# Selective-scan block, attention block and gated state over eight batches

A Trainium2 kernel in raw Bass, and a series of changes to it. Each change is traced through the code, then its result is given.

The kernel runs eight batches of 512 tokens by 256 features, first through a normalised selective-scan block with a gated state, then through attention with a second gate. Each stage is a Python generator that yields steps, and the steps are placed on five instruction queues: SP for transfers, and Scalar, Vector, GpSimd and PE for compute. Every compute step that is marked raises its queue's semaphore by 1, and every transfer raises an `Arrival` semaphore by 16. A step carries a list of such marks, and `emit` turns them into `eng.wait_ge(s, v)` before the instruction. SBUF tiles and PSUM banks pass through `Ring` objects, which hand each buffer on together with the marks of its last user.

## The inputs

The reference program's inputs, by name, type and shape:

~~~text
L0_attn_a_x: float32 [8, 512, 256]
L0_attn_a_ln1_g: float32 [256]
L0_attn_a_ln1_b: float32 [256]
L0_attn_a_ln2_g: float32 [256]
L0_attn_a_ln2_b: float32 [256]
L0_attn_a_rms_w: float32 [256]
L0_attn_a_in_proj_w: float32 [256, 512]
L0_attn_a_conv_w: float32 [256, 4]
L0_attn_a_conv_b: float32 [256]
L0_attn_a_x_proj_w: float32 [256, 96]
L0_attn_a_dt_proj_w: float32 [64, 256]
L0_attn_a_dt_proj_b: float32 [256]
L0_attn_a_A_log: float32 [256, 16]
L0_attn_a_D_param: float32 [256]
L0_attn_a_out_proj_w: float32 [256, 256]
L0_attn_a_ffn_w1: float32 [256, 1024]
L0_attn_a_ffn_b1: float32 [1024]
L0_attn_a_ffn_w2: float32 [1024, 256]
L0_attn_a_ffn_b2: float32 [256]
L0_attn_b_w_att_val: float32 [16, 16, 16]
L0_attn_b_wv_w: float32 [256, 256]
L0_attn_b_wv_b: float32 [256]
L0_attn_b_out_w: float32 [256, 256]
L0_attn_b_out_b: float32 [256]
L0_ffn_wf: float32 [256, 256]
L0_ffn_uf: float32 [256, 256]
L0_ffn_bf: float32 [256]
L0_ffn_wi: float32 [256, 256]
L0_ffn_ui: float32 [256, 256]
L0_ffn_bi: float32 [256]
L0_ffn_wc: float32 [256, 256]
L0_ffn_uc: float32 [256, 256]
L0_ffn_bc: float32 [256]
L0_ffn_wo: float32 [256, 256]
L0_ffn_uo: float32 [256, 256]
L0_ffn_bo: float32 [256]
L0_ffn_in_c: float32 [256]
~~~

## The kernel

This version passes the check below. Parts that the changes do not touch are left out, as marked.

~~~python
import numpy as np
import concourse.bass as bass
from concourse import mybir
from contextlib import ExitStack
F32 = mybir.dt.float32
BF16 = mybir.dt.bfloat16
ALU = mybir.AluOpType
ACT = mybir.ActivationFunctionType
AXIS = mybir.AxisListType
P = 128
D = 256
NB, L = 8, 512
NT = L // P
NF = D // P
NS = 16
SG = 4
EB = P // SG
NJ = D // EB
TAPS = 4
RANK = 64
HID = 4 * D
NH, HD = 16, 16
HU = NH // 2
VW = 32
EPS = 1e-5
VEC = {}
# ... lines 27 to 29 left out
NVEC = sum(w for _, w in VEC.values())
ROWS = ["ln1_g", "ln1_b", "ffn_b2", "bo"]
ATT_ROWS = ["wv_b", "out_b"]
OPS = {
# ... lines 34 to 41 left out
def marks(after):
    for mark in after:
        if isinstance(mark, list):
            yield from marks(mark)
        elif mark is not None:
            yield mark
def op(name, *operands, **modes):
    return name, operands, modes
def size(ap):
    return int(np.prod(ap.shape[1:]))
# ... lines 52 to 67 left out
    def __init__(self, queue, issues, after, sem, by):
        self.queue, self.issues, self.after, self.sem, self.by = queue, issues, after, sem, by
    def start(self):
        return max([self.queue.free] + [Queue.due.get(m, 0.0) for m in marks(self.after)])
# ... lines 72 to 96 left out
    def __init__(self, sem, slow=1.0, least=0.0):
        self.sem, self.count, self.passed, self.steps, self.least = sem, 0, {}, [], least
        self.free, self.slow = 0.0, slow
    def waits(self, after):
        need = {}
        for mark in marks(after):
            s, v = mark
            if v > self.passed.get(s, 0):
                need[s] = max(need.get(s, 0), v)
        return list(need.items())
    def do(self, issue, *after):
        return Step(self, [issue], after, self, 1)
    def quiet(self, issue, *after):
        return Step(self, [issue], after, None, 0)
    def group(self, issues, *after):
        return Step(self, issues, after, self, 1)
    def emit(self, eng):
        for need, issue, sem, by in self.steps:
            for s, v in need:
                eng.wait_ge(s, v)
            name, operands, modes = issue
            ins = OPS[name](eng)(*operands, **modes)
            if sem is not None:
                ins.then_inc(sem, by)
class Arrival:
    issued, free = 0.0, 0.0
    def __init__(self, sem):
        self.sem, self.count = sem, 0
    def load(self, queue, out, in_, *after):
        return Step(queue, [op("dma_start", out, in_)], after, self, 16)
class Ring:
    def __init__(self, items):
        self.items = [(x, None) for x in items]
    def take(self):
        return self.items.pop(0)
    def give(self, item, *marks):
        self.items.append((item, list(marks)))
WAIT = "wait"
def grab(ring):
    while not ring.items:
        yield WAIT
    return ring.take()
def until(there):
    while not there():
        yield WAIT
class Stream:
    def __init__(self, steps):
        self.steps, self.step, self.over, self.handicap = steps, WAIT, False, 0.0
    def go(self, mark=None):
        try:
            self.step = self.steps.send(mark)
        except StopIteration:
            self.over = True
# ... lines 150 to 168 left out
def build(nc, t_in, out):
    ctx = ExitStack()
    with ctx:
        sem = lambda name: ctx.enter_context(nc.semaphore(name))
# ... lines 173 to 176 left out
        ARENA = 53180
        arena = ctx.enter_context(nc.sbuf_tensor("arena", [P, ARENA], F32))
# ... lines 179 to 193 left out
        psum = ctx.enter_context(nc.psum_tensor("psum", [P, 8, L], F32))
        bank = lambda i: psum[:, i, :]
        dram = lambda name, shape, dt: nc.dram_tensor(name, shape, dt, kind="Internal").ap()
# ... lines 197 to 244 left out
        NSLOT = 6
# ... lines 246 to 306 left out
        def start_state(*after):
            z = pool.do(op("memset", c_state, 0.0), *after).now()
            for f in range(NF):
                z = pool.do(op("tensor_scalar", c_state[:, f, :], c_state[:, f, :], col("in_c", f), None, ALU.add), z, small_ready).now()
            return z
        def normalise(src, dst, ready, which, free=None):
            st, m, r = stats[which], mv[which], rstd[which]
            for t in range(NT):
                a = yield dve.do(op("bn_stats", st[:, t, :], src[:, t, :]), ready)
            for t in range(NT):
                b_ = yield dve.do(op("bn_aggr", m[:, t, :], st[:, t, :]), a)
            c = yield dve.do(op("tensor_scalar", r.unsqueeze(2), m[:, :, 1:2], EPS, None, ALU.add), b_)
            c = yield pool.do(op("tensor_tensor", r, r, neg_half, ALU.pow), c, minus_half)
            for t in range(NT):
                d_ = yield dve.do(op("tensor_scalar", dst[:, t, :], src[:, t, :], m[:, t, 0:1], r[:, t:t + 1],
                                                           ALU.subtract, ALU.mult), c, free)
            return d_
        def turn(src, f, ready, to, free):
            return pe.group([op("transpose", to[:, t * P:(t + 1) * P], src[:, t, f * P:(f + 1) * P], ident)
                             for t in range(NT)], ready, free, small_ready)
        def product(outs, *after):
            for o, terms in outs:
                for k, (l, r) in enumerate(terms):
                    issue = op("matmul", o, l, r, start=k == 0, stop=k == len(terms) - 1)
                    done = yield (pe.do if k == len(terms) - 1 else pe.quiet)(issue, *after)
            return done
        def halves(v):
            return v.rearrange("p (u d) -> p u d", u=2)
        def token_halves():
            return [slice(0, 2), slice(2, 4)]
        def token_product(ps, tiles, lhsT, rhs, *after):
            return product([(halves(ps)[:, t - tiles.start, :], [(lhsT[:, k, t * P:(t + 1) * P], rhs[:, k, :]) for k in range(NF)])
                            for t in range(tiles.start, tiles.stop)], *after)
# ... lines 340 to 385 left out
        zeros = pool.do(op("memset", c_state, 0.0)).now()
        cleared = [act.do(op("activation", x, c_state[:, 0, :], ACT.Copy), zeros).now() for x, _ in banks1.items]
        banks1.items = [(x, [m]) for (x, _), m in zip(banks1.items, cleared)]
        state = {"c": start_state(cleared), "sent": []}
        bc_sent, bc_in = [arrive(f"bc_out{i}") for i in range(2)], [arrive(f"bc_in{i}") for i in range(2)]
        dd_sent, dd_in = arrive("dd_out"), [arrive(f"dd_in{i}") for i in range(NSLOT)]
        x_sent = [arrive(f"x_sent{i}") for i in range(2)]
        xwo_sent = [arrive(f"xwo_sent{i}") for i in range(2)]
        S = {"xc": {}, "sz": {}, "xh": {}, "xb2": {}, "dd": {}, "bc": {}, "y_free": [None] * NF, "scans": 0, "yT": {}, "du": {}, "fed": [], "scanned": [], "z": {}, "xi": {}, "convs": 0, "dd_read": {},
             "bc_read": {}, "xi_free": None, "dbc_free": None, "dd_out_free": None, "xc_free": [None, None],
             "sz_free": [None, None], "xh_free": [None, None], "ddb_free": [None] * NSLOT, "bcb_free": [None, None],
             "x_sent": {}, "bc_src": {}, "dd_src": {}, "bcb_freed": [-1, -1],
             "dd_loads": 0, "dd_used": 0, "backs": 0, "back_loads": 0, "outs": 0, "x_back_free": None, "xh_read": {}, "xh_back_free": None, "gates": 0}
        xh_sent = [arrive(f"xh_sent{i}") for i in range(4)]
        back_in = arrive("back_in")
        def back_loads():
            for b in range(NB):
                yield from until(lambda: b in S["xh"] and S["backs"] == b)
                yield back_in.load(sp, x_back, t_in["x"][b].rearrange("(t p) d -> p t d", p=P), S["x_back_free"])
                S["x_back"] = yield back_in.load(sp, xh_back, xh_dram[b % 4].rearrange("t p d -> p t d"), S["xh"][b], S["xh_back_free"])
                S["xh_read"][b] = S["x_back"]
                S["back_loads"] = b + 1
        def x_fetches():
            for b in range(1, NB):
                yield from until(lambda: b - 1 in S["xh"])
                x_loads[b] = yield load_x(b, S["xh"][b - 1])
        def mamba_front(b):
            i = b % 2
            yield from until(lambda: b in x_loads)
            x_ok = x_loads[b]
            xn_ok = yield from normalise(x_front, x_front, x_ok, 0)
            h, f2 = yield from grab(tmp)
            h0_ok = yield from normalise(x_front, tok(h), xn_ok, 0, f2)
            hg_ok = yield pool.do(op("tensor_tensor", tok(h), tok(h), over_tiles(row("ln1_g")), ALU.mult), h0_ok, small_ready)
            h_ok = yield pool.do(op("tensor_tensor", tok(h), tok(h), over_tiles(row("ln1_b")), ALU.add), hg_ok)
            xh_ok = yield pool.do(op("tensor_tensor", x_front, x_front, tok(h), ALU.add), h_ok)
            S["xh"][b] = yield xh_sent[b % 4].load(sp, xh_dram[b % 4].rearrange("t p d -> p t d"), x_front, xh_ok, S["xh_read"].get(b - 4))
            mT, f3 = yield from grab(tmp)
            for t in range(NT):
                q = yield dve.do(op("tensor_tensor_reduce", out=tok(mT)[:, t, :], in0=tok(h)[:, t, :], in1=tok(h)[:, t, :],
                                    scale=1.0, scalar=0.0, op0=ALU.mult, op1=ALU.add,
                                    accum_out=rstd[0][:, t:t + 1]), h_ok, f3)
            q = yield dve.do(op("tensor_scalar", rstd[0], rstd[0], 1.0 / D, EPS, ALU.mult, ALU.add), q)
            q = yield pool.do(op("tensor_tensor", rstd[0], rstd[0], neg_half, ALU.pow), q)
            for t in range(NT):
                m_ok = yield dve.do(op("tensor_scalar", tok(h)[:, t, :], tok(h)[:, t, :], rstd[0][:, t:t + 1], None, ALU.mult),
                                    q, xh_ok)
            for f in range(NF):
                ps, pf = yield from grab(banks1)
                turned = yield turn(tok(h), f, m_ok, ps, pf)
                mT_ok = yield act.do(op("activation", feat(mT)[:, f, :], ps, ACT.Copy, scale=col("rms_w", f)), turned, q)
                banks1.give(ps, mT_ok)
            tmp.give(h, turned)
            for part in range(2):
                if part == 0:
                    yield from until(lambda: S["convs"] >= b)
                else:
                    yield from until(lambda: S["outs"] >= b - 1)
                for f in range(NF):
                    ps, pf = yield from grab(banks1)
                    mm = yield from product([(ps, [(w_in[:, k, part * D + f * P:part * D + (f + 1) * P], feat(mT)[:, k, :])
                                                   for k in range(NF)])], mT_ok, pf, mamba_ready)
                    if part == 0:
                        xi_ok = ok = yield act.do(op("activation", xi_pad[:, f, TAPS - 1:], ps, ACT.Copy), mm, S["xi_free"], zero_pad)
                    else:
                        z_ok = ok = yield act.do(op("activation", sz[i][:, f, :], ps, ACT.Copy, scale=0.5), mm, S["sz_free"][i])
                    banks1.give(ps, ok)
            tmp.give(mT, mm)
            S["z"][b], S["xi"][b] = z_ok, xi_ok
        def mamba_middle(b):
# ... lines 456 to 466 left out
            S["convs"] = b + 1
            th, tz = dd_out[:, :, 0, :], dd_out[:, :, 1, :]
            th_ok = yield act.do(op("activation", th, feat(cv), ACT.Tanh), c_ok, S["dd_out_free"])
            tz_ok = yield act.do(op("activation", tz, sz[i], ACT.Tanh), z_ok, S["dd_out_free"])
            xc_ok = yield dve.do(op("scalar_tensor_tensor", xc[i], th, 1.0, feat(cv), ALU.add, ALU.mult), th_ok, S["xc_free"][i])
            tmp_middle.give(cv, xc_ok)
            S["sz"][b] = yield dve.do(op("scalar_tensor_tensor", sz[i], tz, 1.0, sz[i], ALU.add, ALU.mult), tz_ok)
            ps, pf = yield from grab(banks1)
            nr = RANK + 2 * NS
            mm = yield from product([(ps[0:nr, :], [(w_xp[:, k, :], xc[i][:, k, :]) for k in range(NF)])], xc_ok, pf)
            dbc_ok = yield act.do(op("activation", dbc[0:nr, :], ps[0:nr, :], ACT.Copy), mm, S["dbc_free"])
            banks1.give(ps, dbc_ok)
            sent = yield bc_sent[i].load(sp, bc_dram[i], dbc[RANK:nr, :], dbc_ok, S["bc_read"].get(b - 2))
            src = bc_dram[i].rearrange("(c s q g) t -> s q c g t", c=2, s=SG, q=2)
            S["bc_src"][b] = (src, sent)
            v, fv = yield from grab(tmp_middle)
            for f in range(NF):
                ps, pf = yield from grab(banks1)
                mm = yield from product([(ps, [(w_dt[0:RANK, f * P:(f + 1) * P], dbc[0:RANK, :])])], dbc_ok, pf)
                v_ok = yield act.do(op("activation", feat(v)[:, f, :], ps, ACT.Identity, bias=col("dt_b", f)), mm, fv)
                banks1.give(ps, v_ok)
            S["dbc_free"] = [mm, sent]
            u, fu = yield from grab(tmp_middle)
            ln, w_ = dd_out[:, :, 0, :], dd_out[:, :, 1, :]
            a_ok = yield dve.do(op("scalar_tensor_tensor", u, v, -1.0, v, ALU.mult, ALU.min), v_ok, fu)
            u_ok = yield act.do(op("activation", u, u, ACT.Exp), a_ok)
            w_ok = yield dve.do(op("tensor_scalar", w_, feat(u), 1.0, -1.0, ALU.add, ALU.add), u_ok, S["sz"][b])
            ln_ok = yield act.do(op("activation", ln, feat(u), ACT.Ln, bias=1.0), u_ok, xc_ok)
            r_ok = yield dve.do(op("tensor_tensor", w_, feat(u), w_, ALU.subtract), w_ok)
            s_ok = yield dve.do(op("tensor_tensor", ln, ln, w_, ALU.add), r_ok, ln_ok)
            d_ok = yield dve.do(op("scalar_tensor_tensor", ln, feat(v), 0.0, ln, ALU.max, ALU.add), s_ok)
            tmp_middle.give(u, r_ok, ln_ok)
            tmp_middle.give(v, d_ok)
            S["du"][b] = du_ok = yield pool.do(op("tensor_tensor", dd_out[:, :, 1, :], dd_out[:, :, 0, :], xc[i], ALU.mult), d_ok)
            sent = yield dd_sent.load(sp, dd_dram[i].rearrange("(f p) c t -> p f c t", p=P), dd_out, d_ok, du_ok, S["dd_read"].get(b - 2))
            S["dd_out_free"] = sent
            S["dd_src"][b] = sent
        def bc_spread():
            for b in range(NB):
                for q in range(2):
                    yield from until(lambda: b in S["bc_src"] and S["bcb_freed"][q] == b - 1)
                    src, sent = S["bc_src"][b]
                    for s in range(SG):
                        got = yield bc_in[q].load(sp, bcb[q][s * EB:(s + 1) * EB], src[s, q].partition_broadcast(EB), sent,
                                                  S["bcb_free"][q])
                    S["bc"][b, q] = got
                    S["bc_read"].setdefault(b, []).append(got)
        def dd_spread():
            for n in range(NB * NJ):
                b, j, place = n // NJ, n % NJ, n % NSLOT
                yield from until(lambda: n < S["dd_used"] + NSLOT and b in S["dd_src"])
                for s in range(SG):
                    got = yield dd_in[place].load(sp, ddb[s * EB:(s + 1) * EB, place, :, :],
                                                  dd_dram[b % 2][j * EB:(j + 1) * EB], S["dd_src"][b], S["ddb_free"][place])
                S["dd"][b, j] = got
                S["dd_read"].setdefault(b, []).append(got)
        def scan_feed(b):
            for f in range(NF):
                for q in range(2):
                    for jj in range(NJ // NF):
                        j = f * (NJ // NF) + jj
                        place = (b * NJ + j) % NSLOT
                        yield from until(lambda: (b, j) in S["dd"] and (b, q) in S["bc"])
                        hb, fh = yield from grab(hb_ring)
                        bx_ok = yield pool.do(op("tensor_tensor", hb, ddb[:, place, 1:2, :].to_broadcast([P, 2, L]),
                                                 bcb[q][:, 0, :, :], ALU.mult), S["dd"][b, j], S["bc"][b, q], fh)
                        dA, fa = yield from grab(dA_ring)
                        for g in range(2):
# ... lines 535 to 537 left out
                        if q == 1:
                            S["ddb_free"][place] = [dA_ok, bx_ok]
                            S["dd_used"] += 1
                        S["fed"].append((dA, dA_ok, hb, bx_ok))
        def mamba_scan(b):
            i = b % 2
            for f in range(NF):
                for q in range(2):
                    held = []
                    for jj in range(NJ // NF):
                        yield from until(lambda: S["fed"])
                        dA, dA_ok, hb, bx_ok = S["fed"].pop(0)
                        for g in range(2):
                            h_ok = yield dve.do(op("tensor_tensor_scan", hb[:, g, :], dA[:, g, :], hb[:, g, :], 0.0,
                                                   ALU.mult, ALU.add), dA_ok, bx_ok)
                        dA_ring.give(dA, h_ok)
                        hc_ok = yield dve.do(op("tensor_tensor", hb, hb, bcb[q][:, 1, :, :], ALU.mult), h_ok)
                        held.append((hb, hc_ok))
                    if f == NF - 1:
                        S["bcb_free"][q], S["bcb_freed"][q] = hc_ok, b
                    S["scanned"].append((b, f, q, held))
        def mamba_sum(b):
            i = b % 2
            for f in range(NF):
                for q in range(2):
                    yield from until(lambda: S["scanned"])
                    _, _, _, held = S["scanned"].pop(0)
                    y_ok = yield pe.group([op("matmul", y_banks[f][jj * EB:(jj + 1) * EB, :], sel, hb[:, g, :],
                                              start=(q == 0 and g == 0), stop=(q == 1 and g == 1))
                                           for g in range(2) for jj, (hb, _) in enumerate(held)],
                                          [m for _, m in held], S["y_free"][f], small_ready)
                    for hb, _ in held:
                        hb_ring.give(hb, y_ok)
                a = yield dve.do(op("scalar_tensor_tensor", xc[i][:, f, :], xc[i][:, f, :], col("D", f), y_banks[f],
                                    ALU.mult, ALU.add), y_ok, S["du"][b])
                S["y_free"][f] = a
                S["yT"][b] = yield dve.do(op("tensor_tensor", xc[i][:, f, :], xc[i][:, f, :], sz[i][:, f, :], ALU.mult), a)
            S["sz_free"][i] = S["yT"][b]
            S["scans"] = b + 1
        def mamba_back(b):
# ... lines 578 to 580 left out
            for tiles in token_halves():
                ps, pf = yield from grab(banks1)
                mm = yield from token_product(ps, tiles, xc[i], w_out, S["yT"][b], pf)
                x1_ok = yield dve.do(op("tensor_tensor", xh_back[:, tiles, :], halves(ps), xh_back[:, tiles, :], ALU.add), mm, loaded)
                banks1.give(ps, x1_ok)
            S["xc_free"][i] = mm
            S["outs"] = b + 1
            h2, f2 = yield from grab(tmp_back)
            h2_ok = yield from normalise(xh_back, tok(h2), x1_ok, 1, f2)
            xb2_ok = yield pool.do(op("tensor_tensor", x_back, x_back, over_tiles(row("ffn_b2")), ALU.add), loaded)
            s_ok = yield pool.do(op("tensor_tensor", x_back, x_back, xh_back, ALU.add), x1_ok, xb2_ok)
# ... lines 592 to 606 left out
            def second(c, r_ok):
                for t in range(NT):
                    done = yield (pe.do if t == NT - 1 else pe.quiet)(
                        op("matmul", halves(acc[t // 2][0])[:, t % 2, :], feat(r)[:, c % 2, t * P:(t + 1) * P], w2[:, c, :],
                           start=(c == 0 and t % 2 == 0), stop=(c == nh - 1), skip_group_check=True), r_ok, acc[0][1], acc[1][1])
                r_free[c % 2] = done
# ... lines 613 to 630 left out
        def fronts():
            for b in range(NB):
                yield from mamba_front(b)
        def middles():
            for b in range(NB):
                yield from until(lambda: b in S["z"])
                yield from mamba_middle(b)
        def feeds():
            for b in range(NB):
                yield from scan_feed(b)
        def scans():
            for b in range(NB):
                yield from mamba_scan(b)
        def sums():
            for b in range(NB):
                yield from mamba_sum(b)
        def backs():
            for b in range(NB):
                yield from until(lambda: S["scans"] > b)
                yield from mamba_back(b)
                yield from until(lambda: S["backs"] > b)
        def gates():
            for b in range(NB):
                yield from until(lambda: b in S["x_sent"])
                def give(mark):
                    S["backs"], S["x_back_free"] = b + 1, [mark, S["x_sent"][b]]
                yield from gate_step(b, x_back, S["x_new"], give, banks1, tmp_gate, state, xwo_sent, xwo_dram[0])
                S["gates"] = b + 1
        def final_state(banks, *after):
            for tiles in token_halves():
                ps, pf = yield from grab(banks)
                mm = yield from token_product(ps, tiles, c_state, uo, state["c"], pf)
                done = yield dve.do(op("tensor_tensor", cuo[:, tiles, :], halves(ps),
                                       row("bo").unsqueeze(1).to_broadcast([P, 2, D]), ALU.add), mm, *after)
                banks.give(ps, done)
            state["cuo"], state["c_read"] = done, mm
        def first_final_state():
            yield from until(lambda: S["gates"] == NB and early)
            yield from final_state(banks1, early)
        qk_rows = {"q": [0, 0, 1, 1, 0, 2], "k": [0, 1, 0, 1, 2, 0]}
        nrow = 6 * HD
        NU = 2 * NB
        x2_in, xwo_in = [arrive(f"x2_in{i}") for i in range(2)], [arrive(f"xwo_in{i}") for i in range(2)]
        part_sent = [arrive(f"part_sent{i}") for i in range(2)]
        qk_in = [arrive(f"qk_in{i}") for i in range(3)]
        nm_sent, nm_in = arrive("max_sent"), [arrive(f"max_in{i}") for i in range(3)]
        x3_sent = [arrive(f"x3_sent{i}") for i in range(2)]
        xwo2_sent = [arrive(f"xwo2_sent{i}") for i in range(2)]
        first_sent = state["sent"]
        early = []
        everything = []
        T = {"x2": {}, "x2_free": [early] * 3, "parts_free": [early, early], "v": {}, "v_free": [early] * 2,
             "qk_free": [early] * 3, "qk": {}, "part": {}, "part_read": {}, "nm": {}, "nm_free": everything,
             "nm_read": {}, "ot_free": [everything] * 2, "on_free": everything, "oT_free": everything, "mx_free": [everything] * 2,
             "x3": {}, "x_sent": {}, "rden_free": everything, "x_loaded": {}, "ready": {}, "out_loaded": {},
             "v_used": 0, "scored": [], "shifted": [], "weights": [], "ots": [], "exps": 0, "gates": 0, "ends": 0}
        def counts(queues, arrivals):
            return [(x.sem, x.count) for x in queues] + [(a.sem, a.count) for a in arrivals]
        def prepare():
            yield from until(lambda: S["scans"] == NB)
            early.extend(counts([act, dve, pool, pe], [*x_in, *xh_sent, dd_sent, *dd_in, *bc_sent, *bc_in]))
            T["y_banks"] = list(early)
            yield w_att.load(sp, w_v, kn(t_in["w_v"]), early)
            yield w_att.load(sp, att_rows, t_in["att_rows"].partition_broadcast(P), early)
            yield w_att.load(sp, w_o, kn(t_in["w_o"]), early)
            T["ready"]["w"] = yield w_att.load(sp, w_q, t_in["w_q"].rearrange("p (f m) -> p f m", f=NF), early)
            for i in range(2):
                v_set = yield pool.do(op("memset", v_sb[i], 0.0), early)
                T["ready"]["v"] = yield pool.do(op("memset", v_sb[i][:, :, :, HD:HD + 1], 1.0), v_set)
            for i in range(3):
                T["ready"]["ones"] = yield dve.do(op("memset", kp[i][nrow:nrow + 3], 1.0), early)
        def x2_fetches(first, last):
            yield from until(lambda: early)
            for b in range(first, last):
                xs, fs = yield from grab(x_ring)
                xw, fw = yield from grab(x_ring)
                xs_ok = yield x2_in[b % 2].load(sp, tok(xs), x_dram[0][b].rearrange("t p d -> p t d"), fs, early, S["x_sent"][b])
                xw_ok = yield xwo_in[b % 2].load(sp, tok(xw), xwo_dram[0][b].rearrange("t p d -> p t d"), fw, early, first_sent[b])
                T["x_loaded"][b] = xs, xs_ok, xw, xw_ok
        weave(fronts(), backs(), dd_spread(), gates(), feeds(), scans(), sums(), middles(),
              x2_fetches(0, 2), first_final_state(), bc_spread(), x_fetches(), back_loads(), prepare())
        everything.extend(counts([act, dve, pool, pe], [*x_sent, *xwo_sent]))
        state["sent"] = []
        cuo_ok = state["cuo"]
        att_ready, v_set, k_ones = T["ready"]["w"], T["ready"]["v"], T["ready"]["ones"]
        max_banks, st_banks, pv_banks, banks2 = (Ring([]) for _ in range(4))
        max_banks.items = [(x, T["y_banks"]) for x in y_banks]
        banks2.items, st_banks.items, pv_banks.items = banks1.items[0:3], banks1.items[3:5], banks1.items[5:6]
        p_ring.items = [(x, everything) for x, _ in p_ring.items]
        tmp2.items = [(x, early) for x, _ in tmp2.items]
        tmp3.items = [(x, everything) for x, _ in tmp3.items]
        def second_start():
            z = yield pool.do(op("memset", c_state, 0.0), state["c_read"])
            for f in range(NF):
                z = yield pool.do(op("tensor_scalar", c_state[:, f, :], c_state[:, f, :], col("in_c", f), None, ALU.add), z)
            state["c"], T["started"] = z, True
        def attend_front(b):
            i, i3 = b % 2, b % 3
            yield from until(lambda: b in T["x_loaded"])
            xs, xs_ok, xw, xw_ok = T["x_loaded"][b]
            a = yield pool.do(op("tensor_tensor", tok(xw), tok(xw), cuo, ALU.add), xw_ok, cuo_ok)
            a = yield act.do(op("activation", xw, xw, ACT.Tanh), a)
            x2_ok = yield pool.do(op("tensor_tensor", x2[i3], tok(xs), tok(xw), ALU.add), a, xs_ok, T["x2_free"][i3])
            x_ring.give(xs, x2_ok)
            x_ring.give(xw, x2_ok)
            xa, fa = yield from grab(tmp2)
            xa_ok = yield from normalise(x2[i3], tok(xa), x2_ok, 0, fa)
            T["x2"][b] = yield pool.do(op("tensor_tensor", x2[i3], x2[i3], over_tiles(att_rows[:, 1, :]), ALU.add), xa_ok, att_ready)
            xaT, fx = yield from grab(tmp2)
            for f in range(NF):
                ps, pf = yield from grab(banks2)
                turned = yield turn(tok(xa), f, xa_ok, ps, pf)
                k_ok = yield dve.do(op("tensor_copy", feat(xaT)[:, f, :], ps), turned, fx)
                banks2.give(ps, k_ok)
            tmp2.give(xa, turned)
            q, fq = yield from grab(tmp2)
            for f in range(NF):
                ps, pf = yield from grab(banks2)
                mm = yield from product([(ps, [(w_q[:, f, :], feat(xaT)[:, f, :])])], k_ok, pf, att_ready)
                q_ok = yield act.do(op("activation", feat(q)[:, f, :], ps, ACT.Copy), mm, fq)
                banks2.give(ps, q_ok)
            for tiles in token_halves():
                ps, pf = yield from grab(banks2)
                mm = yield from token_product(ps, tiles, feat(xaT), w_v, k_ok, pf)
                for t in range(tiles.start, tiles.stop):
                    v_ok = yield dve.do(op("tensor_tensor", v_sb[i][:, t, :, 0:HD],
                                           halves(ps)[:, t - tiles.start, :].rearrange("p (h e) -> p h e", e=HD),
                                           att_rows[:, 0, :].rearrange("p (h e) -> p h e", e=HD), ALU.add),
                                        mm, att_ready, v_set, T["v_free"][i])
                banks2.give(ps, v_ok)
            T["v"][b] = v_ok
            for n, (src, ok) in enumerate([(q, q_ok), (xaT, k_ok)]):
                pt = parts[n]
                r, fr = yield from grab(tmp2)
                a = yield dve.do(op("tensor_copy", pt[:, 0, :, :], feat(src)), ok, T["parts_free"][n])
                a = yield pool.do(op("tensor_tensor", feat(r), feat(src), pt[:, 0, :, :], ALU.subtract), a, fr)
                a = yield dve.do(op("tensor_copy", pt[:, 1, :, :], feat(r)), a)
                a = yield pool.do(op("tensor_tensor", pt[:, 2, :, :], feat(r), pt[:, 1, :, :], ALU.subtract), a)
                tmp2.give(r, a)
                tmp2.give(src, a, mm)
                sent = None
                for c in range(3):
                    sent = yield part_sent[i].load(sp, part_dram[i][n, c].rearrange("(f p) t -> p f t", p=P), pt[:, c], a, T["part_read"].get(b - 2))
                T["parts_free"][n] = sent
            T["part"][b] = sent
        def fetches():
            for u in range(NU):
                yield from until(lambda: u // 2 in T["part"] and u < T["exps"] + 3)
                b, f, s = u // 2, u % 2, u % 3
                for n, (name, dst) in enumerate([("q", qp[s]), ("k", kp[s])]):
                    for r, c in enumerate(qk_rows[name]):
                        got = yield qk_in[s].load(sp, dst[r * HD:(r + 1) * HD],
                                                  part_dram[b % 2][n, c, f * P:(f + 1) * P, :].rearrange("(h e) t -> e h t", e=HD),
                                                  T["part"][b], T["qk_free"][s])
                T["qk"][u] = got
                if f == 1:
                    T["part_read"][b] = [T["qk"][u - 1], got]
        def attend_scores(u):
            s = u % 3
            for h in range(HU):
                for t in range(NT):
                    ps, pf = yield from grab(max_banks)
                    mm = yield from product([(ps, [(qp[s][0:nrow, h, t * P:(t + 1) * P], kp[s][0:nrow, h, :])])], T["qk"][u], pf)
                    T["scored"].append((ps, mm))
        def attend_max(u):
            s, m = u % 3, mx[u % 2]
            for n in range(HU * NT):
                yield from until(lambda: T["scored"])
                ps, mm = T["scored"].pop(0)
                m_ok = yield dve.do(op("tensor_reduce", m[:, n:n + 1], ps, AXIS.X, ALU.max), mm, T["mx_free"][u % 2])
                max_banks.give(ps, m_ok)
            ps, pf = yield from grab(max_banks)
            n = HU * NT
            turned = yield pe.do(op("transpose", ps[0:n, 0:P], m, ident), m_ok, pf)
            T["mx_free"][u % 2] = turned
            a = yield dve.do(op("tensor_scalar", nm[0:n, :], ps[0:n, 0:P], -1.0, None, ALU.mult), turned, T["nm_free"])
            max_banks.give(ps, a)
            for c in range(3):
                a = yield dve.do(op("tensor_copy", nm_parts[0:n, c, :], nm[0:n, :]), a, T["nm_free"])
                if c < 2:
                    a = yield dve.do(op("tensor_tensor", nm[0:n, :], nm[0:n, :], nm_parts[0:n, c, :], ALU.subtract), a)
            sent = yield nm_sent.load(sp, max_dram[u % 2].rearrange("c r t -> r c t"), nm_parts[0:n], a, T["nm_read"].get(u - 2))
            T["nm_free"] = sent
            T["nm"][u] = yield nm_in[s].load(sp, qp[s][nrow:nrow + 3, :, :], max_dram[u % 2].rearrange("c (h r) t -> c h (r t)", h=HU), sent)
            T["nm_read"][u] = T["nm"][u]
        def attend_exp(u):
            s = u % 3
            for q in range(2):
                for kt in range(NT):
                    held = []
                    for h in range(q * 4, q * 4 + 4):
                        st, sf = yield from grab(st_banks)
                        mm = yield from product([(st, [(kp[s][0:nrow + 3, h, kt * P:(kt + 1) * P], qp[s][0:nrow + 3, h, :])])],
                                                T["nm"][u], T["qk"][u], k_ones, sf)
                        T["shifted"].append((st, mm))
            T["qk_free"][s] = mm
            T["exps"] = u + 1
        def attend_exp2(u):
            for n in range(2 * NT):
                held = []
                for _ in range(4):
                    yield from until(lambda: T["shifted"])
                    st, mm = T["shifted"].pop(0)
                    pt, pf = yield from grab(p_ring)
                    p_ok = yield act.do(op("activation", pt, st, ACT.Exp, scale=HD ** -0.5), mm, pf)
                    st_banks.give(st, p_ok)
                    held.append((pt, p_ok))
                T["weights"].append(held)
# ... lines 839 to 857 left out
        def attend_end(u):
# ... lines 859 to 877 left out
            T["on_free"] = turned
            oT_ok = yield act.do(op("activation", oT[:, f, :], ps, ACT.Copy), turned, T["oT_free"] if f == 0 else None)
            banks2.give(ps, oT_ok)
            if f == 0:
                T["oT_half"] = oT_ok
                return
            i3 = b % 3
            for tiles in token_halves():
                ps, pf = yield from grab(banks2)
                mm = yield from token_product(ps, tiles, oT, w_o, oT_ok, T["oT_half"], pf)
                x3_ok = yield dve.do(op("tensor_tensor", x2[i3][:, tiles, :], halves(ps), x2[i3][:, tiles, :], ALU.add), mm, T["x2"][b])
                banks2.give(ps, x3_ok)
            T["oT_free"] = mm
            T["x3"][b] = x3_ok
            T["x_sent"][b] = yield x3_sent[b % 2].load(sp, x_dram[1][b].rearrange("t p d -> p t d"), x2[i3], x3_ok)
        def second_gate(b):
            def give(mark):
                T["x2_free"][b % 3] = [mark, T["x_sent"][b]]
            yield from gate_step(b, x2[b % 3], T["x3"][b], give, banks2, tmp3, state, xwo2_sent, xwo_dram[1])
        def attend_fronts():
            for b in range(NB):
                yield from until(lambda: T["v_used"] >= b - 1 and T["gates"] >= b - 2)
                yield from attend_front(b)
        def attend_all_scores():
            for u in range(NU):
                yield from until(lambda: u in T["qk"])
                yield from attend_scores(u)
        def attend_maxes():
            for u in range(NU):
                yield from attend_max(u)
        def attend_exps():
            for u in range(NU):
                yield from until(lambda: u in T["nm"])
                yield from attend_exp(u)
        def attend_exps2():
            for u in range(NU):
                yield from attend_exp2(u)
        def attend_all_values():
            for u in range(NU):
                yield from until(lambda: T["ends"] >= u - 1)
                yield from attend_values(u)
        def attend_ends():
            for u in range(NU):
                yield from until(lambda: T["ots"])
                yield from attend_end(u)
                T["ends"] = u + 1
        def second_gates():
            for b in range(NB):
                yield from until(lambda: b in T["x3"] and "started" in T)
                yield from second_gate(b)
                T["gates"] = b + 1
        out_sent = [arrive(f"out_sent{i}") for i in range(2)]
        out_in = [arrive(f"out_in{i}") for i in range(NB)]
        def out_fetches():
            yield from until(lambda: T["ends"] == NU)
            over = counts([act, dve, pool, pe], [*part_sent, *qk_in, *nm_in])
            for b in range(NB):
                yield from until(lambda: len(state["sent"]) > b)
                yield out_in[b].load(sp, out_x[b], x_dram[1][b].rearrange("t p d -> p t d"), over, T["x_sent"][b])
                T["out_loaded"][b] = yield out_in[b].load(sp, out_xwo[b], xwo_dram[1][b].rearrange("t p d -> p t d"), over,
                                                          state["sent"][b])
        def out_step(b):
            loaded = T["out_loaded"][b]
            a = yield (pool if b % 3 == 2 else dve).do(op("tensor_tensor", out_xwo[b], out_xwo[b], cuo, ALU.add), loaded, state["cuo"])
            a = yield act.do(op("activation", out_xwo[b], out_xwo[b], ACT.Tanh), a)
            a = yield dve.do(op("tensor_tensor", out_x[b], out_x[b], out_xwo[b], ALU.add), a)
            yield out_sent[b % 2].load(sp, out[b].rearrange("(t p) d -> p t d", p=P), out_x[b], a)
# ... lines 945 to 951 left out
        def _(e):
            sp.emit(e)
            for s, v in sp.waits(finals):
                e.wait_ge(s, v)
        @block.scalar
        def _(e):
            act.emit(e)
        @block.vector
        def _(e):
            dve.emit(e)
        @block.gpsimd
        def _(e):
            pool.emit(e)
        @block.tensor
        def _(e):
            pe.emit(e)
def kernel(**inputs):
# ... lines 969 to 986 left out
    sel = np.tile(np.eye(EB, dtype=np.float32), (SG, 1))
# ... lines 988 to 997 left out
    for name, v in arrays.items():
        feed[f"{name}_dram"] = np.ascontiguousarray(v)
        t_in[name] = nc.dram_tensor(f"{name}_dram", v.shape, F32, kind="ExternalInput").ap()
    out = nc.dram_tensor("out_dram", (NB, L, D), F32, kind="ExternalOutput").ap()
# ... lines 1002 to 1005 left out
~~~

## The check

Each version is built for the chip and then run in the instruction-level simulator with its race detector on. The run must end, and the outputs must be finite and agree with the reference within bounds. A version can fail by a data race (a PSUM bank conflict among them), a semaphore race, a deadlock, NaN or inf, wrong values, a read of memory that it has not written, or a refusal by the build. The simulator fills memory that was never written with NaN and refuses most reads of bytes that still belong to an earlier tile.

## Change 1, to the kernel above

~~~diff
--- before.py
+++ after.py
@@ -416,8 +416,9 @@
             xn_ok = yield from normalise(x_front, x_front, x_ok, 0)
             h, f2 = yield from grab(tmp)
             h0_ok = yield from normalise(x_front, tok(h), xn_ok, 0, f2)
-            hg_ok = yield pool.do(op("tensor_tensor", tok(h), tok(h), over_tiles(row("ln1_g")), ALU.mult), h0_ok, small_ready)
-            h_ok = yield pool.do(op("tensor_tensor", tok(h), tok(h), over_tiles(row("ln1_b")), ALU.add), hg_ok)
+            front_engine = dve if b == 0 else pool
+            hg_ok = yield front_engine.do(op("tensor_tensor", tok(h), tok(h), over_tiles(row("ln1_g")), ALU.mult), h0_ok, small_ready)
+            h_ok = yield front_engine.do(op("tensor_tensor", tok(h), tok(h), over_tiles(row("ln1_b")), ALU.add), hg_ok)
             xh_ok = yield pool.do(op("tensor_tensor", x_front, x_front, tok(h), ALU.add), h_ok)
             S["xh"][b] = yield xh_sent[b % 4].load(sp, xh_dram[b % 4].rearrange("t p d -> p t d"), x_front, xh_ok, S["xh_read"].get(b - 4))
             mT, f3 = yield from grab(tmp)
~~~

For batch 0 alone, the `ln1_g` multiply and the `ln1_b` add in `mamba_front` move from the GpSimd queue to the Vector queue; later batches keep them on GpSimd. Two things are to be checked: whether both Vector operations run only after `h0_ok` and `small_ready` have been waited for, and whether every later reader or writer of `tok(h)` is ordered behind the mark `h_ok` now takes from `dve`.

The multiply is issued with `h0_ok, small_ready` as its marks, and `do` hands both to the step whichever queue it belongs to; `emit` places the resulting `eng.wait_ge(s, v)` before the instruction. `h0_ok` is the mark of the last of the four `tensor_scalar` writes to `dst` in `normalise`, on Vector's strict FIFO queue, so it covers all four token tiles of `tok(h)`. The add lists `hg_ok`, so the in-place result is waited for even though both operations share an engine. Both operations therefore stand behind both marks.

`h_ok` is now a Vector count above `h0_ok`. The GpSimd add that rewrites `x_front` waits for it, so the earlier `normalise` reads of `x_front` are over too. The four `tensor_tensor_reduce` reads wait on `h_ok, f3`. The in-place `tensor_scalar` on `tok(h)` waits on `q, xh_ok`, and so on GpSimd's read. `turn` waits on `m_ok`, and `tmp.give(h, turned)` hands the tile on with PE's mark. Each later access has a wait behind the one before it.

Verdict: it passes the check.

Result: the version passed the check.

## Change 2, to the kernel above

~~~diff
--- before.py
+++ after.py
@@ -497,7 +497,7 @@
             d_ok = yield dve.do(op("scalar_tensor_tensor", ln, feat(v), 0.0, ln, ALU.max, ALU.add), s_ok)
             tmp_middle.give(u, r_ok, ln_ok)
             tmp_middle.give(v, d_ok)
-            S["du"][b] = du_ok = yield pool.do(op("tensor_tensor", dd_out[:, :, 1, :], dd_out[:, :, 0, :], xc[i], ALU.mult), d_ok)
+            S["du"][b] = du_ok = yield (dve if b == 0 else pool).do(op("tensor_tensor", dd_out[:, :, 1, :], dd_out[:, :, 0, :], xc[i], ALU.mult), d_ok)
             sent = yield dd_sent.load(sp, dd_dram[i].rearrange("(f p) c t -> p f c t", p=P), dd_out, d_ok, du_ok, S["dd_read"].get(b - 2))
             S["dd_out_free"] = sent
             S["dd_src"][b] = sent
@@ -551,10 +551,11 @@
                             h_ok = yield dve.do(op("tensor_tensor_scan", hb[:, g, :], dA[:, g, :], hb[:, g, :], 0.0,
                                                    ALU.mult, ALU.add), dA_ok, bx_ok)
                         dA_ring.give(dA, h_ok)
-                        hc_ok = yield dve.do(op("tensor_tensor", hb, hb, bcb[q][:, 1, :, :], ALU.mult), h_ok)
+                        hc_ok = yield (pool if jj == 0 and q == 1 else dve).do(
+                            op("tensor_tensor", hb, hb, bcb[q][:, 1, :, :], ALU.mult), h_ok)
                         held.append((hb, hc_ok))
                     if f == NF - 1:
-                        S["bcb_free"][q], S["bcb_freed"][q] = hc_ok, b
+                        S["bcb_free"][q], S["bcb_freed"][q] = [m for _, m in held], b
                     S["scanned"].append((b, f, q, held))
         def mamba_sum(b):
             i = b % 2
@@ -726,11 +727,12 @@
             state["c"], T["started"] = z, True
         def attend_front(b):
             i, i3 = b % 2, b % 3
+            front_engine = dve if b == 0 else pool
             yield from until(lambda: b in T["x_loaded"])
             xs, xs_ok, xw, xw_ok = T["x_loaded"][b]
-            a = yield pool.do(op("tensor_tensor", tok(xw), tok(xw), cuo, ALU.add), xw_ok, cuo_ok)
+            a = yield front_engine.do(op("tensor_tensor", tok(xw), tok(xw), cuo, ALU.add), xw_ok, cuo_ok)
             a = yield act.do(op("activation", xw, xw, ACT.Tanh), a)
-            x2_ok = yield pool.do(op("tensor_tensor", x2[i3], tok(xs), tok(xw), ALU.add), a, xs_ok, T["x2_free"][i3])
+            x2_ok = yield front_engine.do(op("tensor_tensor", x2[i3], tok(xs), tok(xw), ALU.add), a, xs_ok, T["x2_free"][i3])
             x_ring.give(xs, x2_ok)
             x_ring.give(xw, x2_ok)
             xa, fa = yield from grab(tmp2)
@@ -749,6 +751,21 @@
                 mm = yield from product([(ps, [(w_q[:, f, :], feat(xaT)[:, f, :])])], k_ok, pf, att_ready)
                 q_ok = yield act.do(op("activation", feat(q)[:, f, :], ps, ACT.Copy), mm, fq)
                 banks2.give(ps, q_ok)
+            for n, src, ok in [(1, xaT, k_ok), (0, q, q_ok)]:
+                pt = parts[n]
+                def send(c, ok):
+                    return part_sent[i].load(sp, part_dram[i][n, c].rearrange("(f p) t -> p f t", p=P), pt[:, c], ok, T["part_read"].get(b - 2))
+                r, fr = yield from grab(tmp2)
+                a = yield dve.do(op("tensor_copy", pt[:, 0, :, :], feat(src)), ok, T["parts_free"][n])
+                yield send(0, a)
+                a = yield front_engine.do(op("tensor_tensor", feat(r), feat(src), pt[:, 0, :, :], ALU.subtract), a, fr)
+                a = yield dve.do(op("tensor_copy", pt[:, 1, :, :], feat(r)), a)
+                yield send(1, a)
+                a = yield front_engine.do(op("tensor_tensor", pt[:, 2, :, :], feat(r), pt[:, 1, :, :], ALU.subtract), a)
+                T["parts_free"][n] = yield send(2, a)
+                tmp2.give(r, a)
+            tmp2.give(q, a)
+            T["part"][b] = T["parts_free"][0]
             for tiles in token_halves():
                 ps, pf = yield from grab(banks2)
                 mm = yield from token_product(ps, tiles, feat(xaT), w_v, k_ok, pf)
@@ -759,20 +776,7 @@
                                         mm, att_ready, v_set, T["v_free"][i])
                 banks2.give(ps, v_ok)
             T["v"][b] = v_ok
-            for n, (src, ok) in enumerate([(q, q_ok), (xaT, k_ok)]):
-                pt = parts[n]
-                r, fr = yield from grab(tmp2)
-                a = yield dve.do(op("tensor_copy", pt[:, 0, :, :], feat(src)), ok, T["parts_free"][n])
-                a = yield pool.do(op("tensor_tensor", feat(r), feat(src), pt[:, 0, :, :], ALU.subtract), a, fr)
-                a = yield dve.do(op("tensor_copy", pt[:, 1, :, :], feat(r)), a)
-                a = yield pool.do(op("tensor_tensor", pt[:, 2, :, :], feat(r), pt[:, 1, :, :], ALU.subtract), a)
-                tmp2.give(r, a)
-                tmp2.give(src, a, mm)
-                sent = None
-                for c in range(3):
-                    sent = yield part_sent[i].load(sp, part_dram[i][n, c].rearrange("(f p) t -> p f t", p=P), pt[:, c], a, T["part_read"].get(b - 2))
-                T["parts_free"][n] = sent
-            T["part"][b] = sent
+            tmp2.give(xaT, a, mm)
         def fetches():
             for u in range(NU):
                 yield from until(lambda: u // 2 in T["part"] and u < T["exps"] + 3)
~~~

The change moves batch-0 operations to Vector and the first `hb` product of each `q == 1` group to GpSimd, and sends each piece of `parts` once computed, before the value product. Two things are to be checked: whether `part_sent[i]` reaching `T["parts_free"][1]` means every send from `parts[1]` has landed, and whether the `held` marks in `S["bcb_free"]` cover every read of `bcb[q]`.

For each batch the loop `for n, src, ok in [(1, xaT, k_ok), (0, q, q_ok)]:` makes six sends, all on `part_sent[i]`. In batch 0 the sends of `parts[1]` account for 16, 32 and 48, and 48 is stored in `T["parts_free"][1]`. The sends of `parts[0]` account for 64, 80 and 96; the first of them waits for one Vector copy, not for the earlier sends. `fetches` waits for 96, the full count, but batch 1's `tensor_copy` into `parts[1]` waits for 48.

The Trainium skill, "DMA: Bandwidth & Descriptors", says that increments of a later transfer can fill the count awaited for an earlier one on a shared semaphore. Ten engines through four sends give 40, and eight increments from the other six already make 48, while those six owe 18 for the first three sends. Vector then overwrites `parts[1]` while it is being sent.

At f == 1 `held` holds all four product marks. For q == 1 the GpSimd mark follows the f == 0 product on the same in-order queue, and Vector's last mark covers its earlier reads. The scans before the products wait for the `bx_ok` reads, so `bcb[q]` is covered.

Verdict: it fails with a semaphore race.

Result: the version failed with a semaphore race.

~~~text
SemaphoreRace: DVE (I-5370) waits for semaphore $136 part_sent0 >= 48, which can be met by SP (I-688) (incremented it to 16), SP (I-690) (incremented it to 32), SP (I-692) (incremented it to 48) and also by SP (I-694) (incremented it to 64), SP (I-696) (incremented it to 80), SP (I-698) (incremented it to 96): on hardware the wait may pass after either.
~~~

## Change 3, to the kernel above

~~~diff
--- before.py
+++ after.py
@@ -726,11 +726,12 @@
             state["c"], T["started"] = z, True
         def attend_front(b):
             i, i3 = b % 2, b % 3
+            front_engine = dve if b == 0 else pool
             yield from until(lambda: b in T["x_loaded"])
             xs, xs_ok, xw, xw_ok = T["x_loaded"][b]
-            a = yield pool.do(op("tensor_tensor", tok(xw), tok(xw), cuo, ALU.add), xw_ok, cuo_ok)
+            a = yield front_engine.do(op("tensor_tensor", tok(xw), tok(xw), cuo, ALU.add), xw_ok, cuo_ok)
             a = yield act.do(op("activation", xw, xw, ACT.Tanh), a)
-            x2_ok = yield pool.do(op("tensor_tensor", x2[i3], tok(xs), tok(xw), ALU.add), a, xs_ok, T["x2_free"][i3])
+            x2_ok = yield front_engine.do(op("tensor_tensor", x2[i3], tok(xs), tok(xw), ALU.add), a, xs_ok, T["x2_free"][i3])
             x_ring.give(xs, x2_ok)
             x_ring.give(xw, x2_ok)
             xa, fa = yield from grab(tmp2)
@@ -905,6 +906,7 @@
         def attend_maxes():
             for u in range(NU):
                 yield from attend_max(u)
+            st_banks.items += max_banks.items
         def attend_exps():
             for u in range(NU):
                 yield from until(lambda: u in T["nm"])
~~~

The change runs two adds of `attend_front` on Vector for batch 0, and appends the banks of `max_banks` to `st_banks` once `attend_maxes` has finished. Two things are to be checked: whether each appended bank is free of further `max_banks` users and carries the mark of its last reader, and whether the Vector adds into `tok(xw)` and `x2[0]` are ordered against all other accesses to those buffers.

`attend_scores` takes `HU * NT` = 32 banks per unit, 512 over the 16 units, and each goes through `T["scored"]` to `attend_max`, which pops 32 per unit. When the loop in `attend_maxes` ends, all 512 have been popped, and each unit's extra bank for the transpose has been returned. Every return is `max_banks.give(ps, m_ok)` or `max_banks.give(ps, a)`, a Vector mark of the bank's reader. `st_banks.items` is its own slice, `banks1.items[3:5]`, so the `+=` adds the two `y_banks` with those marks. `attend_exp` passes `sf` to `product`, and PE waits for the reader before writing.

For batch 0 the Vector add into `tok(xw)` waits on `xw_ok, cuo_ok`. Tanh waits on that add, and the add into `x2[0]` waits on Tanh, on `xs_ok` and on `T["x2_free"][0]`, which is `early`. Both ring tiles return with `x2_ok`, so a refill waits for it. `normalise` takes `x2_ok`, GpSimd's in-place add takes the later `xa_ok`, and `attend_end` writes `x2[0]` behind `T["x2"][b]`. Both places hold.

Verdict: it passes the check.

Result: the version passed the check.

## Change 4, on top of change 3

~~~diff
--- before.py
+++ after.py
@@ -416,8 +416,9 @@
             xn_ok = yield from normalise(x_front, x_front, x_ok, 0)
             h, f2 = yield from grab(tmp)
             h0_ok = yield from normalise(x_front, tok(h), xn_ok, 0, f2)
-            hg_ok = yield pool.do(op("tensor_tensor", tok(h), tok(h), over_tiles(row("ln1_g")), ALU.mult), h0_ok, small_ready)
-            h_ok = yield pool.do(op("tensor_tensor", tok(h), tok(h), over_tiles(row("ln1_b")), ALU.add), hg_ok)
+            front_engine = dve if b == 0 else pool
+            hg_ok = yield front_engine.do(op("tensor_tensor", tok(h), tok(h), over_tiles(row("ln1_g")), ALU.mult), h0_ok, small_ready)
+            h_ok = yield front_engine.do(op("tensor_tensor", tok(h), tok(h), over_tiles(row("ln1_b")), ALU.add), hg_ok)
             xh_ok = yield pool.do(op("tensor_tensor", x_front, x_front, tok(h), ALU.add), h_ok)
             S["xh"][b] = yield xh_sent[b % 4].load(sp, xh_dram[b % 4].rearrange("t p d -> p t d"), x_front, xh_ok, S["xh_read"].get(b - 4))
             mT, f3 = yield from grab(tmp)
@@ -497,7 +498,7 @@
             d_ok = yield dve.do(op("scalar_tensor_tensor", ln, feat(v), 0.0, ln, ALU.max, ALU.add), s_ok)
             tmp_middle.give(u, r_ok, ln_ok)
             tmp_middle.give(v, d_ok)
-            S["du"][b] = du_ok = yield pool.do(op("tensor_tensor", dd_out[:, :, 1, :], dd_out[:, :, 0, :], xc[i], ALU.mult), d_ok)
+            S["du"][b] = du_ok = yield (dve if b == 0 else pool).do(op("tensor_tensor", dd_out[:, :, 1, :], dd_out[:, :, 0, :], xc[i], ALU.mult), d_ok)
             sent = yield dd_sent.load(sp, dd_dram[i].rearrange("(f p) c t -> p f c t", p=P), dd_out, d_ok, du_ok, S["dd_read"].get(b - 2))
             S["dd_out_free"] = sent
             S["dd_src"][b] = sent
@@ -551,10 +552,11 @@
                             h_ok = yield dve.do(op("tensor_tensor_scan", hb[:, g, :], dA[:, g, :], hb[:, g, :], 0.0,
                                                    ALU.mult, ALU.add), dA_ok, bx_ok)
                         dA_ring.give(dA, h_ok)
-                        hc_ok = yield dve.do(op("tensor_tensor", hb, hb, bcb[q][:, 1, :, :], ALU.mult), h_ok)
+                        hc_ok = yield (pool if jj == 0 and q == 1 else dve).do(
+                            op("tensor_tensor", hb, hb, bcb[q][:, 1, :, :], ALU.mult), h_ok)
                         held.append((hb, hc_ok))
                     if f == NF - 1:
-                        S["bcb_free"][q], S["bcb_freed"][q] = hc_ok, b
+                        S["bcb_free"][q], S["bcb_freed"][q] = [m for _, m in held], b
                     S["scanned"].append((b, f, q, held))
         def mamba_sum(b):
             i = b % 2
@@ -750,6 +752,21 @@
                 mm = yield from product([(ps, [(w_q[:, f, :], feat(xaT)[:, f, :])])], k_ok, pf, att_ready)
                 q_ok = yield act.do(op("activation", feat(q)[:, f, :], ps, ACT.Copy), mm, fq)
                 banks2.give(ps, q_ok)
+            for n, src, ok in [(1, xaT, k_ok), (0, q, q_ok)]:
+                pt = parts[n]
+                def send(c, ok):
+                    return part_sent[i].load(sp, part_dram[i][n, c].rearrange("(f p) t -> p f t", p=P), pt[:, c], ok, T["part_read"].get(b - 2))
+                r, fr = yield from grab(tmp2)
+                a = yield dve.do(op("tensor_copy", pt[:, 0, :, :], feat(src)), ok, T["parts_free"][n])
+                yield send(0, a)
+                a = yield front_engine.do(op("tensor_tensor", feat(r), feat(src), pt[:, 0, :, :], ALU.subtract), a, fr)
+                a = yield dve.do(op("tensor_copy", pt[:, 1, :, :], feat(r)), a)
+                yield send(1, a)
+                a = yield front_engine.do(op("tensor_tensor", pt[:, 2, :, :], feat(r), pt[:, 1, :, :], ALU.subtract), a)
+                T["parts_free"][n] = yield send(2, a)
+                tmp2.give(r, a)
+            tmp2.give(q, a)
+            T["part"][b] = T["parts_free"][0]
             for tiles in token_halves():
                 ps, pf = yield from grab(banks2)
                 mm = yield from token_product(ps, tiles, feat(xaT), w_v, k_ok, pf)
@@ -760,20 +777,7 @@
                                         mm, att_ready, v_set, T["v_free"][i])
                 banks2.give(ps, v_ok)
             T["v"][b] = v_ok
-            for n, (src, ok) in enumerate([(q, q_ok), (xaT, k_ok)]):
-                pt = parts[n]
-                r, fr = yield from grab(tmp2)
-                a = yield dve.do(op("tensor_copy", pt[:, 0, :, :], feat(src)), ok, T["parts_free"][n])
-                a = yield pool.do(op("tensor_tensor", feat(r), feat(src), pt[:, 0, :, :], ALU.subtract), a, fr)
-                a = yield dve.do(op("tensor_copy", pt[:, 1, :, :], feat(r)), a)
-                a = yield pool.do(op("tensor_tensor", pt[:, 2, :, :], feat(r), pt[:, 1, :, :], ALU.subtract), a)
-                tmp2.give(r, a)
-                tmp2.give(src, a, mm)
-                sent = None
-                for c in range(3):
-                    sent = yield part_sent[i].load(sp, part_dram[i][n, c].rearrange("(f p) t -> p f t", p=P), pt[:, c], a, T["part_read"].get(b - 2))
-                T["parts_free"][n] = sent
-            T["part"][b] = sent
+            tmp2.give(xaT, a, mm)
         def fetches():
             for u in range(NU):
                 yield from until(lambda: u // 2 in T["part"] and u < T["exps"] + 3)
~~~

The change moves more batch-0 operations to Vector and the first `hb` product of each `q == 1` group to GpSimd, and sends `parts` piece by piece before the value product. Two things are to be checked: whether the `held` marks in `S["bcb_free"]` cover every read of `bcb[q]`, and whether `part_sent[i]` reaching `T["parts_free"][1]` means every send from `parts[1]` has landed.

At f == 1 the list `[m for _, m in held]` has the four product marks. For q == 0 all four are Vector's, on a strict FIFO queue, so the last covers the f == 0 reads. For q == 1 the jj == 0 mark is GpSimd's. It follows the f == 0 GpSimd product on the same queue, and completes only when all eight cores, each in order, are done. The `bx_ok` reads precede the scans that wait for them. So `S["bcb_free"]` covers every read.

`part_sent[i]` counts six sends in batch 0: three from `parts[1]` up to 48, then three from `parts[0]` up to 96. The second three wait on their copies and subtractions, not on the first three landing, so SP can have both groups in flight. Batch 1's first `tensor_copy` into `parts[1]` lists `T["parts_free"][1]`, the 48.

Per the Trainium skill, "DMA: Bandwidth & Descriptors", a 128-partition transfer runs on 16 engines that each add 1 independently. Twelve engines past four sends give 48 with four engines past none. The wait passes while `parts[1]` is still being read, and Vector overwrites it.

Verdict: it fails with a semaphore race.

Result: the version failed with a semaphore race.

~~~text
SemaphoreRace: DVE (I-5369) waits for semaphore $136 part_sent0 >= 48, which can be met by SP (I-688) (incremented it to 16), SP (I-690) (incremented it to 32), SP (I-692) (incremented it to 48) and also by SP (I-694) (incremented it to 64), SP (I-696) (incremented it to 80), SP (I-698) (incremented it to 96): on hardware the wait may pass after either.
~~~
